# A change to a kernel

A Trainium2 kernel in raw Bass. Each change is traced through the code before it is run; then its result is given, and at the end why.

## The inputs

From the reference program:

~~~python
kernel_name = 'mk_flamingo_gated_d4_seqx_r8_8bc4fb'
~~~

The reference program's inputs, by name, type and shape:

~~~text
x: float32 [16, 128, 256]
ctx_2048: float32 [16, 128, 256]
g_xattn: float32 [4]
g_ffn: float32 [4]
L0_xattn_ssm_kernel: float32 [16, 256]
L0_xattn_D: float32 [16]
L0_ffn_router_w: float32 [64, 256]
L0_ffn_gate_up_proj: float32 [64, 128, 256]
L0_ffn_down_proj: float32 [64, 256, 64]
L0_ffn_shared_gate_w: float32 [64, 256]
L0_ffn_shared_up_w: float32 [64, 256]
L0_ffn_shared_down_w: float32 [256, 64]
L0_ffn_shared_expert_gate_w: float32 [1, 256]
L1_xattn_Wq: float32 [256, 256]
L1_xattn_Wk: float32 [256, 256]
L1_xattn_Wv: float32 [256, 256]
L1_ffn_router_w: float32 [256, 8]
L1_ffn_w1: float32 [8, 256, 1024]
L1_ffn_w2: float32 [8, 512, 256]
L1_ffn_w_gate: float32 [256, 1024]
L1_ffn_w_up: float32 [256, 1024]
L1_ffn_w_down: float32 [1024, 256]
L2_xattn_Wq: float32 [256, 256]
L2_xattn_bq: float32 [256]
L2_xattn_Wkv: float32 [256, 512]
L2_xattn_bkv: float32 [512]
L2_xattn_Wp: float32 [256, 256]
L2_xattn_bp: float32 [256]
L2_ffn_W1: float32 [1024, 256]
L2_ffn_b1: float32 [1024]
L2_ffn_W2: float32 [256, 1024]
L2_ffn_b2: float32 [256]
L2_ffn_s_act1: float32 [1]
L2_ffn_s_act2: float32 [1]
L3_ffn_w1: float32 [1024, 256]
L3_ffn_w2: float32 [256, 1024]
~~~

## The kernel

This version passes the check below. Parts that the changes do not touch are left out, as marked.

~~~python
from contextlib import ExitStack, contextmanager
import numpy as np
import concourse.bass as bass
from concourse import mybir
F32 = mybir.dt.float32
F16 = mybir.dt.float16
BF16 = mybir.dt.bfloat16
ALU = mybir.AluOpType
ACT = mybir.ActivationFunctionType
AXX = mybir.AxisListType.X
P = 128
NB = 16
D = 256
KT = D // P
T = NB * P
# ... lines 16 to 18 left out
def make_shared(nc, ctx, g_xattn, g_ffn):
    sh = Shared()
    def sb(n, shape, dt=F32):
        return ctx.enter_context(nc.sbuf_tensor(n, shape, dt))
# ... lines 23 to 32 left out
    s_load = sh.s_load = nc.alloc_semaphore(name="setup_load")
# ... lines 34 to 58 left out
class Layernorm:
    def __init__(self, nc, ctx, sh, name):
        self.nc, self.sh = nc, sh
        self.s_stats, self.s_mv, self.s_std, self.s_rstd, self.s_norm = (
            nc.alloc_semaphore(name=f"{name}_{x}") for x in ("stats", "mv", "std", "rstd", "norm"))
        self.stats = ctx.enter_context(nc.sbuf_tensor(name + "_stats", [P, NB, 6], F32))
        self.mv = ctx.enter_context(nc.sbuf_tensor(name + "_mv", [P, NB, 2], F32))
        self.std = ctx.enter_context(nc.sbuf_tensor(name + "_std", [P, NB], F32))
        self.rstd = ctx.enter_context(nc.sbuf_tensor(name + "_rstd", [P, NB], F32))
# ... lines 68 to 96 left out
def long_convolution(nc, sh, x, ctx_flip, ctxT_flip, ssm_pad, ssm_D):
    NH, HD = 16, 8
# ... lines 99 to 103 left out
    R = 3 * HD
# ... lines 105 to 110 left out
    with ExitStack() as ctx:
        def sb(n, shape, dt=F32):
            return ctx.enter_context(nc.sbuf_tensor("conv_" + n, shape, dt))
        def sem(n):
            return nc.alloc_semaphore(name="conv_" + n)
# ... lines 116 to 128 left out
        std = sb("std", [P, NB])
        rstd = sb("rstd", [P, NB])
        shift = sb("shift", [P, NB])
        rows = nc.dram_tensor("conv_rows", [4, NB, P, D], F16, kind="Internal").ap()
        gate = sh.gates[:, 0:1]
        S = ctx.enter_context(nc.psum_tensor("conv_S", [P, NS, HG, 512], F32))
# ... lines 135 to 147 left out
        with nc.Block() as block:
# ... lines 149 to 233 left out
            def _(pool):
# ... lines 235 to 239 left out
                def low(c):
# ... lines 241 to 256 left out
            def _(dve):
# ... lines 258 to 270 left out
                def low(c):
# ... lines 272 to 312 left out
            def _(pe):
                def scores(k):
# ... lines 315 to 319 left out
                    for first, last_column in ((0, P), (P, D)):
                        for i in range(HG):
                            at = slice(i * 32, i * 32 + R)
# ... lines 323 to 326 left out
                def values(q):
# ... lines 328 to 334 left out
                    for mt in range(KT):
                        for cg in range(4):
                            k, h = 2 * q + cg % 2, cg * CG + p
                            at = slice(cg * 32, cg * 32 + 32)
# ... lines 339 to 351 left out
class Transposed:
    PAIRS = NB // 2
    def __init__(self, nc, ctx, sh, name, norm=None):
        self.nc, self.sh, self.norm = nc, sh, norm
        self.s_hi, self.s_lo, self.s_T, self.s_even, self.s_odd = (
            nc.alloc_semaphore(name=f"{name}_{n}") for n in ("hi", "lo", "T", "even", "odd"))
# ... lines 358 to 425 left out
class NormTransposed:
    Q = 4
    QUARTERS = NB // Q
    PAIRS = NB // 2
    BANKS = 4
    def __init__(self, nc, ctx, sh, name):
        self.nc, self.sh = nc, sh
        self.s_stats, self.s_mv, self.s_std, self.s_rstd, self.s_shift, self.s_norm, self.s_T, self.s_hi, self.s_lo = (
            nc.alloc_semaphore(name=f"{name}_{x}") for x in ("stats", "mv", "std", "rstd", "shift", "norm", "T", "hi", "lo"))
        self.stats = ctx.enter_context(nc.sbuf_tensor(name + "_stats", [P, NB, 6], F32))
        self.mv = ctx.enter_context(nc.sbuf_tensor(name + "_mv", [P, NB, 2], F32))
        self.std, self.rstd, self.shift = (ctx.enter_context(nc.sbuf_tensor(f"{name}_{x}", [P, NB], F32)) for x in ("std", "rstd", "shift"))
# ... lines 438 to 444 left out
    def vector(self, dve):
# ... lines 446 to 459 left out
        def low(p):
# ... lines 461 to 535 left out
        self.experts, self.top, self.tiles, self.rows, self.chunk = experts, top, tiles, rows, chunk
# ... lines 537 to 539 left out
class ExpertWeights:
    FIRST = 3
    def __init__(self, nc, ctx, sh, m, w, name):
        self.nc, self.sh, self.m, self.w = nc, sh, m, w
        self.n = m.tiles // m.chunk
        self.s_load = [nc.alloc_semaphore(name=f"{name}_load{i}") for i in range(self.n)]
        self.s_hi, self.s_lo = (nc.alloc_semaphore(name=f"{name}_{x}") for x in ("hi", "lo"))
# ... lines 547 to 575 left out
def route(nc, sh, m, hT, load, router, weights_T, name):
    NE = m.experts
    NR = 65 if m is MOE0 else NE
    NL = NE + 8
    with ExitStack() as ctx:
        def sb(n, shape, dt=F32):
            return ctx.enter_context(nc.sbuf_tensor(f"{name}_{n}", shape, dt))
        def sem(n):
            return nc.alloc_semaphore(name=f"{name}_{n}")
# ... lines 585 to 601 left out
        s_load, s_hi, s_lo, s_L, s_d, s_e, s_comb, s_CT, s_ct, s_out, s_Lc = map(sem, (
# ... lines 603 to 646 left out
                def chained(ins):
                    done[0] += 1
                    ins.then_inc(s_d, 1)
                    dve.wait_ge(s_d, done[0])
# ... lines 651 to 683 left out
def experts(nc, sh, m, load, weights_T, gate, name):
# ... lines 685 to 688 left out
    with ExitStack() as ctx:
        def sb(n, shape, dt=F32):
            return ctx.enter_context(nc.sbuf_tensor(f"{name}_{n}", shape, dt))
        def sems2(n):
            return [nc.alloc_semaphore(name=f"{name}_{n}{u}") for u in range(2)]
# ... lines 694 to 699 left out
        G = ctx.enter_context(nc.psum_tensor(name + "_G", [P, 2, CT], F32))
        U = ctx.enter_context(nc.psum_tensor(name + "_U", [P, 2, CT], F32))
        O = ctx.enter_context(nc.psum_tensor(name + "_O", [P, CT // P, D], F32))
        s_wb, s_G, s_U, s_sg, s_t1, s_a, s_hi, s_lo, s_O = map(sems2, ("wb", "G", "U", "sg", "t1", "a", "hi", "lo", "O"))
        s_res = nc.alloc_semaphore(name=name + "_res")
        s_zero = nc.alloc_semaphore(name=name + "_zero")
# ... lines 706 to 723 left out
        with nc.Block() as block:
# ... lines 725 to 785 left out
            def _(pe):
# ... lines 787 to 796 left out
                def down(f, u, n):
                    pe.wait_ge(s_lo[u], n + 1)
                    for t in range(CT // P):
                        for xp, wp in PRODUCTS:
                            last = nc.tensor.matmul(O[:, t, :], ap[:, u, xp, t * P:(t + 1) * P],
                                                    sh.W[:, f, wp, 4 * P:TW], start=False, stop=False,
                                                    skip_group_check=True)
# ... lines 804 to 807 left out
                def chunk(c, weights):
                    up(c, 0, 0, c * uses[0])
                    pe.wait_ge(s_res, c + 1)
                    for bank in range(2):
                        nc.tensor.matmul(O[:, 2 * bank:2 * bank + 2, :], zero[:, 0:P], zero[:, :], start=True, stop=False,
                                         skip_group_check=True)
# ... lines 814 to 830 left out
class LoadSplit:
    def __init__(self, nc, ctx, items, name):
        self.nc, self.items = nc, items
        self.s_load = [nc.alloc_semaphore(name=f"{name}_load{i}") for i in range(len(items))]
        self.s_hi = nc.alloc_semaphore(name=name + "_hi")
# ... lines 836 to 849 left out
def rms_attention(nc, sh, ctxT, weights, gate, clear):
    NH, HD = 32, 8
    SLOT = 32
# ... lines 853 to 860 left out
    with ExitStack() as ctx:
        def sb(n, shape, dt=F32, where=ctx):
            return where.enter_context(nc.sbuf_tensor("rms_" + n, shape, dt))
        def sem(n):
            return nc.alloc_semaphore(name="rms_" + n)
# ... lines 866 to 871 left out
        s_n, s_hi, s_lo, s_vx, s_zero = map(sem, ("n", "hi", "lo", "vx", "zero"))
# ... lines 873 to 886 left out
        with ExitStack() as inner:
# ... lines 888 to 930 left out
            with nc.Block() as block:
# ... lines 932 to 939 left out
                def _(pe):
                    pe.wait_ge(s_wqd, 1)
                    pe.wait_ge(s_wkvd, 1)
                    for t in range(NB):
                        at = slice(t * P, (t + 1) * P)
# ... lines 945 to 1021 left out
        on = sb("on", [P, 2, NH // 2, HD])
        TT = ctx.enter_context(nc.psum_tensor("rms_TT", [P, NG, P], F16))
        S = ctx.enter_context(nc.psum_tensor("rms_S", [P, 2, 2, HALF, P], F32))
        O = ctx.enter_context(nc.psum_tensor("rms_O", [P, 2, HALF, P], F32))
# ... lines 1026 to 1030 left out
        with nc.Block() as block:
# ... lines 1032 to 1039 left out
            def _(pe):
# ... lines 1041 to 1052 left out
                def scores(n):
# ... lines 1054 to 1058 left out
                    for i in range(HALF):
                        for jj in range(2):
                            g, j = r // 2 * HALF + i, r % 2 * 2 + jj
                            last = nc.tensor.matmul(S[:, n % 2, jj, i, :], kT[j * SLOT:(j + 1) * SLOT, t % 2, g, :],
                                                    qT[j * SLOT:(j + 1) * SLOT, t % 2, g, :], start=True, stop=True,
                                                    skip_group_check=True)
                    last.then_inc(s_S, 1)
                def values(t, half):
# ... lines 1067 to 1071 left out
                    for i in range(HALF):
                        for j in range(GH):
                            at = slice(j * SLOT, (j + 1) * SLOT)
# ... lines 1075 to 1176 left out
MAGIC = 1.5 * 2.0 ** 23
SLOT_TILE = 256
SLOT_TILES = 2 * T // SLOT_TILE + 7
def sparse_mixture(nc, sh, w, router, xs_rows, ys_rows, gate, name):
    NE, NT, NS = 8, 40, 8
# ... lines 1182 to 1186 left out
    with ExitStack() as ctx:
        def sb(n, shape, dt=F32):
            return ctx.enter_context(nc.sbuf_tensor(f"{name}_{n}", shape, dt))
        def sem(n):
            return nc.alloc_semaphore(name=f"{name}_{n}")
# ... lines 1192 to 1195 left out
        std = sb("std", [P, NB])
        rstd = sb("rstd", [P, NB])
# ... lines 1198 to 1212 left out
        before = sb("before", [P, NE, NE])
# ... lines 1214 to 1218 left out
        ones = sb("ones", [P, P], F16)
# ... lines 1220 to 1226 left out
        O = ctx.enter_context(nc.psum_tensor(name + "_O", [P, 4, D], F32))
# ... lines 1228 to 1243 left out
        def slots(i):
            return divmod(i - FIRST, 2)
# ... lines 1246 to 1254 left out
        with nc.Block() as block:
# ... lines 1256 to 1344 left out
            def _(dve):
# ... lines 1346 to 1363 left out
                nc.vector.tensor_tensor(rwp[:, 1, :, :], rw[:, :, :], rwp[:, 0, :, :], ALU.subtract).then_inc(s_rlo, 1)
                for p in range(NB // 2):
                    if p + 1 < NB // 2:
                        normalise(p + 1)
                    dve.wait_ge(s_T, 2 * p + 2)
# ... lines 1369 to 1376 left out
                nc.vector.tensor_tensor(shifted[:, :, :], L[:, :, 0:NE], top8[:, :, 0:1].to_broadcast([P, NB, NE]), ALU.subtract).then_inc(s_sh, 1)
# ... lines 1378 to 1383 left out
                def positions():
                    wide = [P, NB, NE]
# ... lines 1386 to 1399 left out
                    nc.vector.tensor_scalar(slot[:, 0, :], sums[:, 4, :], -1.0, None, ALU.add).then_inc(s_idx, 1)
                    nc.vector.tensor_scalar(slot[:, 1, :], sums[:, 2, :], -1.0, None, ALU.add).then_inc(s_idx, 1)
                def owners():
                    wide = [P, SLOT_TILES, NE]
# ... lines 1404 to 1406 left out
                    nc.vector.tensor_scalar(owner_i[:, :], owner[:, :], -1.0, 4.0, ALU.add, ALU.mult).then_inc(s_own, 1)
# ... lines 1408 to 1419 left out
                def output(c):
                    x = sh.X[:, 4 * c:4 * c + 4, :]
                    nc.vector.scalar_tensor_tensor(out=x, in0=O[:, :, :], scalar=gate, in1=x, op0=ALU.mult, op1=ALU.add).then_inc(s_res, 1)
                    dve.wait_ge(s_res, c + 1)
                def combine(k):
# ... lines 1425 to 1428 left out
                    nc.vector.scalar_tensor_tensor(out=sh.X[:, t, :], in0=sh.H[:, t, :], scalar=wj[:, j, t:t + 1], in1=sh.X[:, t, :],
                                                   op0=ALU.mult, op1=ALU.add).then_inc(s_comb, 1)
# ... lines 1431 to 1478 left out
            def _(pe):
                def transposes(t):
                    pe.wait_ge(s_lo, t + 1)
# ... lines 1482 to 1486 left out
                    last.then_inc(s_T, 1)
# ... lines 1488 to 1496 left out
                def positions():
                    pe.wait_ge(s_M, 1)
                    pe.wait_ge(s_const, 3)
                    nc.tensor.matmul(CP[:, 0:NB * NE], tri[:, :], taken16[:, :, :].rearrange("p t e -> p (t e)"), start=True, stop=False,
                                     skip_group_check=True)
                    for t in range(NB):
                        n = NB - t
                        last = nc.tensor.matmul(CP[:, (t + 1) * NE:(NB + 1) * NE].rearrange("p (n e) -> p n e", e=NE), ones[:, :],
                                                taken16[:, t:t + 1, :].to_broadcast([P, n, NE]), start=False, stop=t == NB - 1,
                                                skip_group_check=True)
# ... lines 1507 to 1516 left out
                def up_slots(i, out, base, first):
                    s, pair = slots(i)
                    for half in range(2):
                        n = 0
                        f = first + 2 * pair + half
                        for wp, xp in PRODUCTS:
                            for k in range(KT):
                                last = nc.tensor.matmul(out[:, half * SLOT_TILE:(half + 1) * SLOT_TILE],
                                                        W[:, bass.ds(f, 1), wp, base + k * P:base + (k + 1) * P],
                                                        xs[:, s % 3, xp * KT + k, :], start=n == 0, stop=n == 5, skip_group_check=True)
# ... lines 1527 to 1529 left out
                def up(i):
                    if dense(i):
                        pe.wait_ge(s_wlo, shared(i)[1] + 1)
                    elif slots(i)[1] == 0:
                        s = slots(i)[0]
# ... lines 1535 to 1539 left out
                    for which, freed, ready, base in ((0, s_sg, s_G, 0), (2, s_a, s_U, 2 * P)):
                        out = gu[:, which + i % 2, :]
# ... lines 1542 to 1545 left out
                        else:
                            last = up_slots(i, out, base, owner_of[slots(i)[0]] + NS)
                        last.then_inc(ready, 1)
                def down_dense(i):
# ... lines 1550 to 1554 left out
                    for sub in range(4):
                        for n, (xp, wp) in enumerate(PRODUCTS):
                            last = nc.tensor.matmul(O[:, sub, :], ap[:, i % 2, xp, sub * P:(sub + 1) * P], W[:, f, wp, 4 * P:TW],
                                                    start=f == 0 and n == 0 and sub % 2 == 0, stop=f == NS - 1 and n == 2,
                                                    skip_group_check=True)
                    return last
                def down_slots(i):
                    s, pair = slots(i)
# ... lines 1563 to 1567 left out
                    for half in range(2):
                        f = owner_of[s] + (NS + 2 * pair + half)
                        for sub in range(2):
                            lo = half * SLOT_TILE + sub * P
                            for n, (xp, wp) in enumerate(PRODUCTS):
                                last = nc.tensor.matmul(O[:, s % 2 * 2 + sub, :], ap[:, i % 2, xp, lo:lo + P], W[:, bass.ds(f, 1), wp, 4 * P:TW],
                                                        start=pair == half == sub == n == 0, stop=pair == 1 and half == 1 and n == 2,
                                                        skip_group_check=True)
# ... lines 1576 to 1581 left out
                pe.wait_ge(s_rlo, 1)
# ... lines 1583 to 1593 left out
class TokensTransposed:
    def __init__(self, nc, ctx, sh, name, ints, ready):
        self.nc, self.sh, self.ints, self.ready = nc, sh, ints, ready
        self.s_T, self.s_read = (nc.alloc_semaphore(name=f"{name}_{n}") for n in ("T", "read"))
        self.TP = ctx.enter_context(nc.psum_tensor(name + "_TP", [P, 2, 4, P], F32))
    def scalar(self, act):
        act.sem_inc(self.s_read, 2)
        with act.Fori(0, NB // 4) as four:
            for i in range(4):
                t = four * 4 + i
                act.wait_ge(self.s_T, t + 1)
                self.nc.scalar.activation(self.sh.hT[:, 0, :, bass.ds(t * P, P)], self.TP[:, i % 2, 0:KT, :], ACT.Copy).then_inc(self.s_read, 1)
    def tensor(self, pe):
        pe.wait_ge(self.ready, 1)
        with pe.Fori(0, NB // 4) as four:
            for i in range(4):
# ... lines 1610 to 1614 left out
                last.then_inc(self.s_T, 1)
class QuantisedWeights:
# ... lines 1617 to 1619 left out
        def sb(n, shape, dt=F32):
            return ctx.enter_context(nc.sbuf_tensor("qf_" + n, shape, dt))
# ... lines 1622 to 1628 left out
    def prepare(self, ctx):
        nc = self.nc
        def sb(n, shape, dt=F32):
            return ctx.enter_context(nc.sbuf_tensor("qf_" + n, shape, dt))
# ... lines 1633 to 1635 left out
        self.s_load, self.s_am, self.s_amx, self.s_c, self.s_w = (
            nc.alloc_semaphore(name="qf_" + n) for n in ("load", "am", "amx", "wchain", "weights"))
    def load(self, sp):
# ... lines 1639 to 1642 left out
        sp.dma_start(self.b2[:, :], a["qf_b2"].partition_broadcast(P)).then_inc(self.s_load, 16)
        sp.dma_start(self.sa[:, 0:1], a["qf_s1"].partition_broadcast(P)).then_inc(self.s_load, 16)
        sp.dma_start(self.sa[:, 1:2], a["qf_s2"].partition_broadcast(P)).then_inc(self.s_load, 16)
# ... lines 1646 to 1649 left out
        self.chained = chain_on(dve, self.s_c)
# ... lines 1651 to 1656 left out
        nc, chained, c, sa, rsa, sw = self.nc, self.chained, self.c, self.sa, self.rsa, self.sw
# ... lines 1658 to 1665 left out
    def hidden_bias(self, dve):
        nc, chained, c, b = self.nc, self.chained, self.c, self.b1
        chained(nc.vector.tensor_scalar(b[:, :], b[:, :], c[:, 2:3], MAGIC, ALU.mult, ALU.add))
        chained(nc.vector.tensor_scalar(b[:, :], b[:, :], MAGIC, 2.0 ** 31 - 1, ALU.subtract, ALU.min))
        chained(nc.vector.tensor_scalar(b[:, :], b[:, :], -2.0 ** 31, c[:, 0:1], ALU.max, ALU.mult))
        chained(nc.vector.tensor_scalar(b[:, :], b[:, :], self.rsa[:, 1:2], None, ALU.mult))
    def output_bias(self, dve):
        nc, chained, c, b = self.nc, self.chained, self.c, self.b2
        chained(nc.vector.tensor_scalar(b[:, :], b[:, :], c[:, 3:4], MAGIC, ALU.mult, ALU.add))
        chained(nc.vector.tensor_scalar(b[:, :], b[:, :], MAGIC, 2.0 ** 31 - 1, ALU.subtract, ALU.min))
        chained(nc.vector.tensor_scalar(b[:, :], b[:, :], -2.0 ** 31, None, ALU.max))
    def divided(self, dve, i):
        f = (self.f1, self.f2)[i]
        self.chained(self.nc.vector.tensor_scalar(f[:, :], f[:, :], self.rsw[:, i:i + 1], MAGIC, ALU.mult, ALU.add))
    def integers(self, dve, i):
        f, w = (self.f1, self.f2)[i], (self.w1, self.w2)[i]
        self.nc.vector.tensor_scalar(w[:, :], f[:, :], MAGIC, None, ALU.subtract).then_inc(self.s_w, 1)
def quantised_attention(nc, sh, a, gate, next_weights, next_gate):
    NH, HD = 16, 16
    SLOT = 2 * HD
# ... lines 1686 to 1688 left out
    with ExitStack() as ctx:
        def sb(n, shape, dt=F32, where=ctx):
            return where.enter_context(nc.sbuf_tensor("qa_" + n, shape, dt))
        def sem(n):
            return nc.alloc_semaphore(name="qa_" + n)
        qT = sb("qT", [P, NG, T], F16)
        kT = sb("kT", [P, NG, T], F16)
        V = sb("V", [P, NB, D], BF16)
        sq = sb("sq", [P, NB, NH])
        wp = sb("wp", [P, 2, KT * D], F16)
        Q, PAIRS = 4, NB // 2
        with ExitStack() as inner:
            cf = sb("cf", [P, KT, T], F32, inner)
# ... lines 1702 to 1710 stand in the diff
            sk, rk, rq = (sb(x, [P, NB, NH], F32, inner) for x in ("sk", "rk", "rq"))
            Z = sb("Z", [P, 3, 2 * D], F32, inner)
            stack = sb("stack", [P, NB, NH, SLOT], F16, inner)
            ints = sb("ints", [P, KT, T], F16, inner)
            sv = sb("sv", [P, KT], F32, inner)
            rsv = sb("rsv", [P, KT], F32, inner)
            next_weights.prepare(inner)
            vT = cf
            HT = inner.enter_context(nc.psum_tensor("qa_hT_TP", [P, 2, KT, 2, P], F32))
            QP = inner.enter_context(nc.psum_tensor("qa_QP", [P, 2, 2, D], F32))
            VP = inner.enter_context(nc.psum_tensor("qa_VP", [P, 2, 512], F32))
# ... lines 1722 to 1731 stand in the diff
            def columns(c):
                return slice(c * Q * P, (c + 1) * Q * P)
            def target(part, p):
                return sh.hT[:, part, :, 2 * p * P:(2 * p + 2) * P]
            def turned(p):
                return HT[:, p % 2, :, :, :].rearrange("p k i q -> p k (i q)")
            def head_group(t, g):
                return stack[:, t, g * GH:(g + 1) * GH, :].rearrange("p h s -> p (h s)")
            def by_head(tile):
                return tile.rearrange("p (h d) -> p h d", d=HD)
            def slots(p, j):
                return stack[:, 2 * p:2 * p + 2, :, j * HD:(j + 1) * HD].rearrange("p t h s -> p (t h) s")
            def of_pair(scales, p):
                return scales[:, 2 * p:2 * p + 2, :].rearrange("p t h -> p (t h)")
            wide = [P, 2 * NH, HD]
            with nc.Block() as block:
                @block.sync
                def _(sp):
# ... lines 1750 to 1757 stand in the diff
                    sp.dma_start(wqf[:, :], a["qa_wq"]).then_inc(s_wq, 16)
                    sp.dma_start(bv[:, :], a["qa_bv"]).then_inc(s_wv, 16)
                    sp.dma_start(bp[:, :], a["qa_bp"].partition_broadcast(P)).then_inc(s_wp, 16)
                    sp.dma_start(wpf[:, :], a["qa_wp"]).then_inc(s_wp, 16)
                    next_weights.load(sp)
                @block.gpsimd
                def _(pool):
                    def context_low(c):
                        pool.wait_ge(s_chi, c + 1)
                        nc.gpsimd.tensor_tensor(cT[:, 1, :, columns(c)], cf[:, :, columns(c)], cT[:, 0, :, columns(c)], ALU.subtract).then_inc(s_clo, 1)
# ... lines 1768 to 1791 stand in the diff
                    for t in range(NB):
                        nc.gpsimd.tensor_tensor(sh.X[:, t, :], sh.X[:, t, :], bp[:, :], ALU.add).then_inc(s_x, 1)
                    for p in range(PAIRS):
                        pool.wait_ge(s_qi, p + 1)
                        nc.gpsimd.tensor_copy(slots(p, 1), slots(p, 0)).then_inc(s_qdup, 1)
                @block.tensor
                def _(pe):
                    def project(p, which, parts, w, done):
# ... lines 1800 to 1807 stand in the diff
                                    last = nc.tensor.matmul(out, parts[:, xp, k, t * P:(t + 1) * P], w[:, wp_, k * D:(k + 1) * D],
                                                            start=False, stop=n == 5, skip_group_check=True)
                                    n += 1
                        last.then_inc(done, 1)
                    def keys(p):
                        pe.wait_ge(s_clo, p // 2 + 1)
                        if p >= 2:
                            pe.wait_ge(s_evk, p - 1)
                        project(p, 1, cT, wk, s_mmk)
                    def queries(p):
                        pe.wait_ge(s_lo, p + 1)
                        if p >= 2:
                            pe.wait_ge(s_evq, p - 1)
                        project(p, 0, sh.hT, wq, s_mmq)
                    def values(n):
                        m, c = divmod(n, Q)
                        if n >= 2:
                            pe.wait_ge(s_evv, n - 1)
# ... lines 1826 to 1831 left out
                        last.then_inc(s_mmv, 1)
                    def rows_turned(p):
                        pe.wait_ge(s_norm, 2 * p + 2)
                        if p >= 2:
                            pe.wait_ge(s_lo, p - 1)
# ... lines 1837 to 1839 left out
                        last.then_inc(s_T, 1)
# ... lines 1841 to 1845 left out
                    def keys_turned(p):
                        pe.wait_ge(s_klo, p + 1)
# ... lines 1848 to 1850 left out
                    def values_turned(p):
                        pe.wait_ge(s_vi, 1)
                        pe.wait_ge(s_tk, PAIRS)
                        if p >= 2:
                            pe.wait_ge(s_tv, p - 1)
                        for i in range(2):
                            for m in range(KT):
                                last = nc.tensor.transpose(TR[:, p % 2, i * KT + m, :], ints[:, m, (2 * p + i) * P:(2 * p + i + 1) * P], sh.identh[:, :])
                        last.then_inc(s_Tv, 1)
                    def queries_turned(p):
                        pe.wait_ge(s_qdup, p + 1)
                        pe.wait_ge(s_tv, PAIRS)
# ... lines 1863 to 1869 stand in the diff
                        keys(p)
                    pe.wait_ge(s_wvlo, 1)
                    for p in range(PAIRS):
                        values(p)
                        rows_turned(p)
                    pe.wait_ge(s_wqlo, 1)
                    pe.wait_ge(s_evk, PAIRS)
                    queries(0)
                    queries(1)
                    for p in range(PAIRS):
                        keys_turned(p)
                    for p in range(PAIRS):
                        values_turned(p)
                    for p in range(PAIRS):
                        if p + 2 < PAIRS:
# ... lines 1885 to 1887 left out
                def _(act):
                    def weights_high(parts, source, ready, n, hi):
                        act.wait_ge(ready, n)
                        nc.scalar.activation(parts[:, 0, :], source[:, :], ACT.Copy).then_inc(hi, 1)
                    def context_high(c):
                        act.wait_ge(s_c[c], 16)
                        nc.scalar.activation(cT[:, 0, :, columns(c)], cf[:, :, columns(c)], ACT.Copy).then_inc(s_chi, 1)
                    def deviations(c):
                        nc.scalar.activation(std[:, quarter(c)], sh.mv[:, quarter(c), 1], ACT.Sqrt, bias=sh.eps[:, 0:1]).then_inc(s_std, 1)
# ... lines 1897 to 1902 stand in the diff
                        nc.scalar.activation(vT[:, m, columns(c)], VP[:, n % 2, :], ACT.Identity, bias=bv[:, m:m + 1]).then_inc(s_evv, 1)
                    def high(p):
                        act.wait_ge(s_T, p + 1)
                        nc.scalar.activation(target(0, p), turned(p), ACT.Copy).then_inc(s_hi, 1)
                    pairs = kT[:, :, :].rearrange("p g (b c r) -> p g b c r", c=P, r=2)
                    def keys_turned(p):
                        act.wait_ge(s_Tk, p + 1)
# ... lines 1910 to 1919 left out
                                             TR[:, p % 2, :, :].rearrange("p (i g) q -> p i g q", i=2), ACT.Copy).then_inc(s_tq, 1)
                    for c in range(Q):
                        deviations(c)
                    weights_high(wk, wkf, s_wk, 16, s_wkhi)
                    for c in range(Q):
                        context_high(c)
                    weights_high(wv, wvf, s_wv, 32, s_wvhi)
# ... lines 1927 to 1932 stand in the diff
                            normalise(PAIRS + 2 * p)
                            normalise(PAIRS + 2 * p + 1)
                        high(p)
                    for p in range(PAIRS):
                        keys_turned(p)
                    for p in range(PAIRS):
                        values_turned(p)
                    act.wait_ge(s_wps, KT)
                    nc.scalar.activation(wp[:, 0, :], wpf[:, :], ACT.Copy).then_inc(s_wphi, 1)
                    for p in range(PAIRS):
                        queries_turned(p)
                @block.vector
                def _(dve):
                    chained = chain_on(dve, s_chain)
                    def scales(c):
                        dve.wait_ge(s_std, c + 1)
                        nc.vector.reciprocal(rstd[:, quarter(c)], std[:, quarter(c)]).then_inc(s_rstd, 1)
                        dve.wait_ge(s_rstd, c + 1)
                        nc.vector.scalar_tensor_tensor(out=shift[:, quarter(c)], in0=sh.mv[:, quarter(c), 0], scalar=-1.0, in1=rstd[:, quarter(c)],
                                                       op0=ALU.mult, op1=ALU.mult).then_inc(s_shift, 1)
                    def low(p):
                        dve.wait_ge(s_hi, p + 1)
                        nc.vector.tensor_tensor(target(1, p), turned(p), target(0, p), ALU.subtract).then_inc(s_lo, 1)
                    def divided(p, scales_, inverse, floor, freed):
                        psum = by_head(QP[:, p % 2, :, :].rearrange("p i d -> p (i d)"))
                        flat, inv = of_pair(scales_, p), of_pair(inverse, p)
                        chained(nc.vector.tensor_reduce(out=flat, in_=psum, axis=AXX, op=ALU.max, apply_absolute_value=True))
                        chained(nc.vector.tensor_scalar(flat, flat, 1.0 / 127.0, floor, ALU.mult, ALU.max))
                        chained(nc.vector.reciprocal(inv, flat))
                        nc.vector.tensor_tensor(by_head(Z[:, p % 3, :]), psum, inv.unsqueeze(2).to_broadcast(wide), ALU.mult).then_inc(freed, 1)
                        dve.wait_ge(freed, p + 1)
                    def keys(p):
                        dve.wait_ge(s_mmk, p + 1)
                        if p >= 3:
# ... lines 1967 to 1974 stand in the diff
                            dve.wait_ge(s_klo, PAIRS)
                        divided(p, sq, rq, 4e-8, s_evq)
                        z = Z[:, p % 3, :]
                        dve.wait_ge(s_Tk, p + 1)
                        nc.vector.tensor_scalar(slots(p, 0), by_head(z), MAGIC, MAGIC, ALU.add, ALU.subtract).then_inc(s_qi, 1)
                    def value_integers():
                        dve.wait_ge(s_evv, PAIRS)
# ... lines 1982 to 1985 left out
                        for m in range(KT):
                            last = nc.vector.tensor_scalar(vT[:, m, :], vT[:, m, :], rsv[:, m:m + 1], MAGIC, ALU.mult, ALU.add)
                        chained(last)
                        nc.vector.tensor_scalar(ints[:, :, :], vT[:, :, :], MAGIC, None, ALU.subtract).then_inc(s_vi, 1)
                    for c in range(Q):
                        scales(c)
                    for p in range(PAIRS):
                        keys(p)
                    next_weights.start(dve)
                    low(0)
                    next_weights.magnitudes(dve, 0)
                    low(1)
                    next_weights.magnitudes(dve, 1)
                    low(2)
                    dve.wait_ge(s_wp, 32)
                    nc.vector.tensor_scalar(bp[:, :], bp[:, :], gate, None, ALU.mult).then_inc(s_bp, 1)
                    low(3)
                    next_weights.scales(dve, next_gate)
                    low(4)
                    next_weights.divided(dve, 0)
                    low(5)
                    next_weights.integers(dve, 0)
                    next_weights.hidden_bias(dve)
                    low(6)
                    next_weights.output_bias(dve)
                    low(7)
# ... lines 2012 to 2014 left out
                    for p in range(PAIRS):
# ... lines 2016 to 2037 left out
        scores = sb("scores", [P, RING, T])
        U8, U16 = mybir.dt.uint8, mybir.dt.uint16
        e8 = sb("e8", [P, RING, T], U8)
# ... lines 2041 to 2051 left out
        with ExitStack() as pctx:
            S = pctx.enter_context(nc.psum_tensor("qa_S", [P, BANKS, QW], F32))
            OY = pctx.enter_context(nc.psum_tensor("qa_OY", [P, 2, NH * HD], F32))
            O, Y = OY[:, 0, :], OY[:, 1, :]
# ... lines 2056 to 2060 left out
            with nc.Block() as block:
# ... lines 2062 to 2069 left out
                def _(pool):
                    def scaled(t):
# ... lines 2072 to 2074 left out
                        nc.gpsimd.tensor_tensor(o, o, inv[:, t % 2, :].unsqueeze(2).to_broadcast([P, NH, HD]), ALU.mult).then_inc(s_scaled, 1)
# ... lines 2076 to 2082 left out
                    def residual(t):
                        pool.wait_ge(s_y, t + 1)
                        nc.gpsimd.tensor_tensor(sh.X[:, t, :], sh.X[:, t, :], y[:, :], ALU.add).then_inc(s_out, 1)
# ... lines 2086 to 2099 left out
                def _(pe):
                    def quarters(a_pass, chosen):
# ... lines 2102 to 2104 left out
                        rows = slice(j * SLOT, (j + 1) * SLOT)
                        for i in chosen:
                            last = nc.tensor.matmul(S[:, banks[i], :], qT[rows, g, t * P:(t + 1) * P], kT[rows, g, parts[i] * QW:(parts[i] + 1) * QW],
# ... lines 2108 to 2132 left out
                    def projected(t, part):
                        if part == 0:
                            pe.wait_ge(s_olo, t + 1)
                        for n in range(3 * KT):
                            (x, w), m = PRODUCTS[n // KT], n % KT
                            last = nc.tensor.matmul(Y[:, part * P:(part + 1) * P], o16[:, x, m, :], wp[:, w, m * D + part * P:m * D + (part + 1) * P],
                                                    start=n == 0, stop=n == 3 * KT - 1)
                        if part:
# ... lines 2141 to 2219 left out
    def chained(ins):
        done[0] += 1
        ins.then_inc(s, 1)
        eng.wait_ge(s, done[0])
    return chained
def quantised_ffn(nc, sh, weights, next_buffers):
# ... lines 2226 to 2231 left out
    with ExitStack() as ctx:
        def sb(n, shape, dt=F32):
            return ctx.enter_context(nc.sbuf_tensor("qf_" + n, shape, dt))
        def sem(n):
            return nc.alloc_semaphore(name="qf_" + n)
        stats = sb("stats", [P, NB, 6])
        mv = sb("mv", [P, NB, 2])
        std, rstd, scale, shift = (sb(x, [P, NB]) for x in ("std", "rstd", "scale", "shift"))
        ones = sb("ones", [1, P])
        Z = sb("Z", [P, 2, Q, D])
# ... lines 2242 to 2247 left out
        O = ctx.enter_context(nc.psum_tensor("qf_O", [P, 2, Q, D], F32))
        (s_ones, s_stats, s_mv, s_std, s_rstd, s_scale, s_shift, s_norm, s_Z, s_ints, s_TI, s_hT, s_H, s_r, s_z, s_hq, s_D, s_O, s_res) = map(sem, (
# ... lines 2250 to 2252 left out
        with nc.Block() as block:
            @block.gpsimd
            def _(pool):
                nc.gpsimd.memset(ones[:, :], 1.0).then_inc(s_ones, 1)
                next_buffers.fill(pool)
            @block.tensor
            def _(pe):
# ... lines 2260 to 2291 left out
                pe.wait_ge(s_ones, 1)
# ... lines 2293 to 2306 left out
            def _(act):
                def deviations(q):
                    act.wait_ge(s_mv, (q + 1) * Q)
                    nc.scalar.activation(std[:, quarter(q)], mv[:, quarter(q), 1], ACT.Sqrt, bias=sh.eps[:, 0:1]).then_inc(s_std, 1)
                def normalise(t):
                    act.wait_ge(s_shift, t // Q + 1)
# ... lines 2313 to 2387 left out
class TernaryWeights:
# ... lines 2389 to 2394 left out
    def prepare(self, ctx):
        nc, F, NF = self.nc, self.F, self.NF
        def sb(n, shape, dt=F32):
            return ctx.enter_context(nc.sbuf_tensor("tf_" + n, shape, dt))
        def sem(n):
            return nc.alloc_semaphore(name="tf_" + n)
# ... lines 2401 to 2428 left out
        self.chained = chain_on(dve, self.s_c)
    def first_scales(self, dve):
        nc, chained = self.nc, self.chained
        dve.wait_ge(self.s_f1, 16)
        chained(nc.vector.tensor_reduce(out=self.s1[:, :], in_=self.f1[:, :, :], axis=AXX, op=ALU.add, apply_absolute_value=True))
# ... lines 2434 to 2436 left out
        nc, chained = self.nc, self.chained
# ... lines 2438 to 2452 left out
        nc, chained = self.nc, self.chained
        dve.wait_ge(self.s_f2, 16)
        chained(nc.vector.tensor_reduce(out=self.s2[:, :], in_=self.f2[:, :, :], axis=AXX, op=ALU.add, apply_absolute_value=True))
# ... lines 2456 to 2459 left out
        nc, chained = self.nc, self.chained
# ... lines 2461 to 2467 left out
class CausalBuffers:
    SLOT, CW, NH, HD = 64, 32, 16, 16
# ... lines 2470 to 2472 left out
        def sb(n, shape, dt=F32):
            return ctx.enter_context(nc.sbuf_tensor("ca_" + n, shape, dt))
# ... lines 2475 to 2493 left out
def causal_attention(nc, sh, a, gate, next_weights, buffers):
    NH, HD = 16, 16
    SLOT = 64
# ... lines 2497 to 2504 left out
    with ExitStack() as ctx:
        def sb(n, shape, dt=F32):
            return ctx.enter_context(nc.sbuf_tensor("ca_" + n, shape, dt))
        def sem(n):
            return nc.alloc_semaphore(name="ca_" + n)
# ... lines 2510 to 2513 left out
        std = sb("std", [P, NB])
        rstd = sb("rstd", [P, NB])
        shift = sb("shift", [P, NB])
# ... lines 2517 to 2523 left out
        on = sb("on", [P, NH, HD])
# ... lines 2525 to 2528 left out
        O = ctx.enter_context(nc.psum_tensor("ca_O", [P, CG, P], F32))
# ... lines 2530 to 2538 left out
        with nc.Block() as block:
# ... lines 2540 to 2694 left out
            def _(pe):
# ... lines 2696 to 2713 left out
                def masked(out, side, r, rows_used, left, right, done):
                    for j in range(2):
                        nc.tensor.matmul(out[:, j, :, :], sh.ident16[:, :], mask[:, side, :, :], start=True, stop=False, skip_group_check=True)
                    for i in range(HALF):
                        for j in range(2):
                            rows = slice(j * SLOT, j * SLOT + rows_used)
# ... lines 2720 to 2781 left out
def ternary_ffn(nc, sh, weights, gate, out):
# ... lines 2783 to 2786 left out
    with ExitStack() as ctx:
        def sb(n, shape, dt=F32):
            return ctx.enter_context(nc.sbuf_tensor("tf_" + n, shape, dt))
        def sem(n):
            return nc.alloc_semaphore(name="tf_" + n)
        stats = sb("stats", [P, NB, 6])
        mv = sb("mv", [P, NB, 2])
        std, rstd, shift, am, inv1, ra = (sb(x, [P, NB]) for x in ("std", "rstd", "shift", "am", "inv1", "ra"))
        am2, inv2, ra2, ga2 = (sb(x, [P, NB]) for x in ("am2", "inv2", "ra2", "ga2"))
        magic = sb("magic", [P, 1])
        Z = sb("Z", [P, NB, D])
# ... lines 2798 to 2806 left out
        O = ctx.enter_context(nc.psum_tensor("tf_O", [P, 2, D], F32))
# ... lines 2808 to 2813 left out
        with nc.Block() as block:
# ... lines 2815 to 2827 left out
            def _(pe):
# ... lines 2829 to 2854 left out
                def down(t):
# ... lines 2856 to 2858 left out
                    for f in range(NF):
                        last = nc.tensor.matmul(O[:, t % 2, :], gT[:, t % 2, f, :], w2[:, f, :], start=f == 0, stop=f == NF - 1,
                                                skip_group_check=True)
# ... lines 2862 to 2990 left out
    before = nc.snapshot_sems()
# ... lines 2992 to 3036 left out
    I = gu.shape[1] // 2
# ... lines 3038 to 3088 left out
~~~

## The check

Each version is built for the chip and then run in the instruction-level simulator with its race detector on. The run must end, and the outputs must be finite and agree with the reference within bounds. A version can fail by a data race, a semaphore race, a deadlock, NaN or inf, wrong values, a read of memory that it has not written, or a refusal by the build. The simulator fills memory that was never written with NaN and refuses most reads of bytes that still belong to an earlier tile.

## Change 1, to the kernel above

~~~diff
--- before.py
+++ after.py
@@ -1702,9 +1702,10 @@
             cT = sb("cT", [P, 2, KT, T], F16, inner)
             wqf, wkf, wvf, wpf = (sb(x, [P, KT * D], F32, inner) for x in ("wqf", "wkf", "wvf", "wpf"))
             wq, wk, wv = (sb(x, [P, 2, KT * D], F16, inner) for x in ("wq", "wk", "wv"))
-            rows = sb("rows", [1, 2, D], F32, inner)
-            rows16 = sb("rows16", [1, 2, 2, D], F16, inner)
-            ones = sb("ones", [1, P], F16, inner)
+            LOWER = P // 4
+            rows = sb("rows", [2 * LOWER, 2, D], F32, inner)
+            rows16 = sb("rows16", [2 * LOWER, 2, D], F16, inner)
+            ones = sb("ones", [2 * LOWER, P], F16, inner)
             bp = sb("bp", [P, D], F32, inner)
             bv = sb("bv", [P, KT], F32, inner)
             std, rstd, shift = (sb(x, [P, NB], F32, inner) for x in ("std", "rstd", "shift"))
@@ -1722,10 +1723,10 @@
             TR = inner.enter_context(nc.psum_tensor("qa_TR", [P, 2, 8, P], F16))
             s_c = [sem(f"c{c}") for c in range(Q)]
             (s_wk, s_wv, s_wq, s_wp, s_b, s_chi, s_clo, s_wkhi, s_wvhi, s_wqhi, s_wklo, s_wvlo, s_wqlo, s_ones, s_rhi, s_rlo, s_bp,
-             s_std, s_rstd, s_shift, s_norm, s_T, s_hi, s_lo, s_mmk, s_mmq, s_mmv, s_evk, s_evq, s_evv, s_chain, s_kz, s_khi, s_klo, s_qi, s_qdup,
+             s_std, s_rstd, s_shift, s_norm, s_T, s_hi, s_lo, s_mmk, s_mmq, s_mmv, s_evk, s_evq, s_evv, s_chain, s_kz, s_ky, s_khi, s_klo, s_qi, s_qdup,
              s_vi, s_Tk, s_tk, s_Tv, s_tv, s_Tq, s_tq, s_sv, s_wps, s_wphi, s_wpl, s_x) = map(sem, (
                  "wk", "wv", "wq", "wp", "b", "chi", "clo", "wkhi", "wvhi", "wqhi", "wklo", "wvlo", "wqlo", "ones", "rhi", "rlo", "bp",
-                 "std", "rstd", "shift", "norm", "T", "hi", "lo", "mmk", "mmq", "mmv", "evk", "evq", "evv", "chain", "kz", "khi", "klo", "qi", "qdup",
+                 "std", "rstd", "shift", "norm", "T", "hi", "lo", "mmk", "mmq", "mmv", "evk", "evq", "evv", "chain", "kz", "ky", "khi", "klo", "qi", "qdup",
                  "vi", "Tk", "tk", "Tv", "tv", "Tq", "tq", "sv", "wps", "wphi", "wpl", "x"))
             def quarter(c):
                 return slice(c * Q, (c + 1) * Q)
@@ -1750,8 +1751,10 @@
                     cols = a["ctxT"].rearrange("p (k n) -> p k n", k=KT)
                     sp.dma_start(wkf[:, :], a["qa_wk"]).then_inc(s_wk, 16)
                     sp.dma_start(cf[:, :, columns(0)], cols[:, :, columns(0)]).then_inc(s_c[0], 16)
-                    sp.dma_start(rows[:, 0, :], a["qa_bq"].partition_broadcast(1)).then_inc(s_b, 16)
-                    sp.dma_start(rows[:, 1, :], a["qa_bk"].partition_broadcast(1)).then_inc(s_b, 16)
+                    sp.wait_ge(s_ones, 1)
+                    for at in (0, LOWER):
+                        sp.dma_start(rows[at:at + 1, 0, :], a["qa_bq"].partition_broadcast(1)).then_inc(s_b, 16)
+                        sp.dma_start(rows[at:at + 1, 1, :], a["qa_bk"].partition_broadcast(1)).then_inc(s_b, 16)
                     for c in range(1, Q):
                         sp.dma_start(cf[:, :, columns(c)], cols[:, :, columns(c)]).then_inc(s_c[c], 16)
                     sp.dma_start(wvf[:, :], a["qa_wv"]).then_inc(s_wv, 16)
@@ -1768,24 +1771,30 @@
                     def weights_low(parts, source, hi, lo):
                         pool.wait_ge(hi, 1)
                         nc.gpsimd.tensor_tensor(parts[:, 1, :], source[:, :], parts[:, 0, :], ALU.subtract).then_inc(lo, 1)
-                    def key_halves(p):
+                    def key_scaled(p):
                         y = by_head(Z[:, p % 3, :])
                         pool.wait_ge(s_kz, p + 1)
-                        nc.gpsimd.tensor_copy(slots(p, 0), y).then_inc(s_khi, 1)
+                        nc.gpsimd.tensor_tensor(y, y, of_pair(sk, p).unsqueeze(2).to_broadcast(wide), ALU.mult).then_inc(s_ky, 1)
+                    def key_low(p):
                         pool.wait_ge(s_khi, p + 1)
-                        nc.gpsimd.tensor_tensor(slots(p, 1), y, slots(p, 0), ALU.subtract).then_inc(s_klo, 1)
+                        nc.gpsimd.tensor_tensor(slots(p, 1), by_head(Z[:, p % 3, :]), slots(p, 0), ALU.subtract).then_inc(s_klo, 1)
+                    nc.gpsimd.memset(rows[:, :, :], 0.0).then_inc(s_ones, 1)
                     nc.gpsimd.memset(ones[:, :], 1.0).then_inc(s_ones, 1)
                     weights_low(wk, wkf, s_wkhi, s_wklo)
-                    pool.wait_ge(s_b, 32)
-                    nc.gpsimd.tensor_copy(rows16[:, 0, :, :], rows[:, :, :]).then_inc(s_rhi, 1)
+                    pool.wait_ge(s_b, 64)
+                    nc.gpsimd.tensor_copy(rows16[:, :, :], rows[:, :, :]).then_inc(s_rhi, 1)
                     pool.wait_ge(s_rhi, 1)
-                    nc.gpsimd.tensor_tensor(rows16[:, 1, :, :], rows[:, :, :], rows16[:, 0, :, :], ALU.subtract).then_inc(s_rlo, 1)
+                    low = slice(LOWER, 2 * LOWER)
+                    nc.gpsimd.tensor_tensor(rows16[low, :, :], rows[low, :, :], rows16[low, :, :], ALU.subtract).then_inc(s_rlo, 1)
                     for c in range(Q):
                         context_low(c)
                     weights_low(wv, wvf, s_wvhi, s_wvlo)
                     weights_low(wq, wqf, s_wqhi, s_wqlo)
                     for p in range(PAIRS):
-                        key_halves(p)
+                        key_scaled(p)
+                        if p:
+                            key_low(p - 1)
+                    key_low(PAIRS - 1)
                     next_weights.greatest(pool)
                     pool.wait_ge(s_norm, NB)
                     pool.wait_ge(s_bp, 1)
@@ -1800,8 +1809,7 @@
                         for i in range(2):
                             t = 2 * p + i
                             out = QP[:, p % 2, i, :]
-                            for part in range(2):
-                                nc.tensor.matmul(out, ones[0:1, :], rows16[0:1, part, which, :], start=part == 0, stop=False, skip_group_check=True)
+                            nc.tensor.matmul(out, ones[:, :], rows16[:, which, :], start=True, stop=False, skip_group_check=True)
                             n = 0
                             for xp, wp_ in PRODUCTS:
                                 for k in range(KT):
@@ -1863,7 +1871,7 @@
                         if p >= 2:
                             pe.wait_ge(s_tq, p - 1)
                         stack_turned(p, s_Tq)
-                    pe.wait_ge(s_ones, 1)
+                    pe.wait_ge(s_ones, 2)
                     pe.wait_ge(s_rlo, 1)
                     pe.wait_ge(s_wklo, 1)
                     for p in range(PAIRS):
@@ -1897,6 +1905,9 @@
                     def normalise(t):
                         act.wait_ge(s_shift, t // Q + 1)
                         nc.scalar.activation(sh.H[:, t, :], sh.X[:, t, :], ACT.Identity, bias=shift[:, t:t + 1], scale=rstd[:, t:t + 1]).then_inc(s_norm, 1)
+                    def key_high(p):
+                        act.wait_ge(s_ky, p + 1)
+                        nc.scalar.activation(slots(p, 0), by_head(Z[:, p % 3, :]), ACT.Copy).then_inc(s_khi, 1)
                     def value_columns(n):
                         m, c = divmod(n, Q)
                         act.wait_ge(s_mmv, n + 1)
@@ -1927,6 +1938,8 @@
                     weights_high(wq, wqf, s_wq, 16, s_wqhi)
                     for t in range(PAIRS):
                         normalise(t)
+                    for p in range(PAIRS):
+                        key_high(p)
                     for p in range(PAIRS):
                         value_columns(p)
                         if p < PAIRS // 2:
@@ -1967,8 +1980,7 @@
                             dve.wait_ge(s_klo, p - 2)
                         divided(p, sk, rk, 1e-8, s_evk)
                         z = Z[:, p % 3, :]
-                        chained(nc.vector.tensor_scalar(z, z, MAGIC, MAGIC, ALU.add, ALU.subtract))
-                        nc.vector.tensor_tensor(by_head(z), by_head(z), of_pair(sk, p).unsqueeze(2).to_broadcast(wide), ALU.mult).then_inc(s_kz, 1)
+                        nc.vector.tensor_scalar(z, z, MAGIC, MAGIC, ALU.add, ALU.subtract).then_inc(s_kz, 1)
                     def queries(p):
                         dve.wait_ge(s_mmq, p + 1)
                         if p < 3:
~~~

### Trace

1. Hunks in order.
- 1702: `rows` becomes [64, 2, 256] fp32, `rows16` [64, 2, 256] fp16, `ones` [64, 128] fp16; `LOWER` = 32.
- 1722: new semaphore `s_ky`.
- 1750: SP waits `s_ones` >= 1, then four bias DMAs into partitions 0 and 32 of `rows`, each +16 on `s_b`.
- 1768: Pool's `key_halves` splits into `key_scaled` (in place on `Z`, reads `sk`, incs `s_ky`) and `key_low`; a new memset of `rows` incs `s_ones`; `s_b` wait 64; `rows16` written whole, then partitions 32 to 63 again; the key loop is skewed by one.
- 1800: one bias matmul over 64 partitions into `QP[:, p % 2, i, :]`.
- 1863: PE waits `s_ones` >= 2.
- 1897, 1927: ACT gains `key_high`, which writes `slots(p, 0)` and incs `s_khi`; its loop stands before `value_columns`.
- 1967: DVE drops the multiply by `sk`; the rounding op incs `s_kz`.

2. Names and shapes. The tuple and the string list both gain `ky` after `kz`, so they stay aligned. `rows` stays 2048 bytes per partition, `rows16` falls from 2048 to 1024, `ones` stays 256: no growth. The matmul contracts over 64 partitions from partition 0 on both operands, with output [128, 256]. The Pool subtract has all three operands at partition 32, in SBUF. `key_high` is an SBUF fp32 to fp16 Copy of shape [128, 32, 16], the same form as `weights_high`.

3. Bias values. After the memset and DMAs, `rows` holds b in partitions 0 and 32 and zero elsewhere. The copy gives hi = fp16(b) in both; the subtract over `low` replaces partition 32 by b - hi and leaves 33 to 63 at 0 - 0. The ones matmul sums hi + lo, which is what the two removed matmuls summed. All 64 partitions of `rows16` are written before `s_rlo`. `start=True` for `i` = 1 clears the bank's bits after the `i` = 0 group has finished in PE order, and the data stays; the following `start=False` matmuls add onto the columns just written.

4. `s_ones` now has two producers, both on Pool:
`nc.gpsimd.memset(rows[:, :, :], 0.0).then_inc(s_ones, 1)`
`nc.gpsimd.memset(ones[:, :], 1.0).then_inc(s_ones, 1)`
No wait stands between them. `pe.wait_ge(s_ones, 2)` needs both, so it is unambiguous. `sp.wait_ge(s_ones, 1)` is meant for the first. Could the second increment be the one that meets it? The Trainium skill, "GPSIMD Engine Reference", says an instruction completes only when all eight cores are done, with the writes landed; "TensorE: Matmul & The Clock Gate" calls GPSIMD strict FIFO per Q7 core. Both memsets cover partitions 0 to 63, so cores 0 to 3 each work through `rows` first and `ones` second. The same GPSIMD page warns that consecutive Pool instructions are no barrier between cores, but that concerns reading another core's partitions; here each core passes the first memset before the second, so the all-core completion of the second is reached after every core has left the first. Neither page states in words that the increments land in issue order, so some doubt stays on this wait. It is followed further in step 9.

5. Bias DMAs. Four increments of 16 make 64, and `pool.wait_ge(s_b, 64)` is the full count, so no partial sum meets it. The four destinations are disjoint. The memset reaches Pool's copy through `s_ones`, SP's issue and `s_b`. `pool.wait_ge(s_rhi, 1)` orders the in-place subtract after the copy. SP's new wait depends on Pool's first printed instruction, which waits on nothing, so the later loads are only delayed.

6. Key pipeline on `Z[:, p % 3, :]`. The chain for pair p: DVE `divided` writes Z and waits `freed`; rounding incs `s_kz`; Pool `key_scaled` waits `s_kz` >= p + 1 and incs `s_ky`; ACT `key_high` waits `s_ky` >= p + 1 and incs `s_khi`; Pool `key_low` waits `s_khi` >= p + 1 and incs `s_klo`.
- p = 0: slot 0, waits 1, 1, 1; `key_low(0)` is issued after `key_scaled(1)`, which touches slot 1.
- p = 3: DVE rewrites slot 0 after `dve.wait_ge(s_klo, p - 2)` = 1, that is `key_low(0)`, which itself followed ACT's read of slot 0.
- p = 7: slot 1, DVE waits `s_klo` >= 5, `key_low(4)`, the last reader of slot 1. The trailing `key_low(PAIRS - 1)` brings `s_klo` to 8.
Pool's own read of Z after its in-place multiply is ordered through `s_ky` and `s_khi`. `sk` is written by chained DVE ops before the `s_kz` increment, and each pair has its own columns. The removed `chained` wait guarded the DVE multiply only, which is gone. In `queries`, `if p < 3: dve.wait_ge(s_klo, PAIRS)` covers the reuse of Z. PE's `keys_turned` waits `s_klo` >= p + 1, which implies `key_high(p)`. Each of these semaphores has one kind of producer, and every Pool producer sits behind its own wait.

7. Does moving `key_high` ahead of `value_columns` close a cycle? ACT order: `deviations`, weights and context highs, `normalise(0..7)`, `key_high(0..7)`, then values. `key_high(7)` needs `key_scaled(7)`, which needs DVE `keys(7)`, which needs `s_mmk` >= 8 and `s_klo` >= 5. PE runs all eight `keys(p)` before `values`; they wait on `s_clo` (Pool `context_low`, ahead of the key loop) and `s_evk` >= p - 1 (DVE `divided(p - 2)`). PE `keys(7)` needs `divided(5)`, which needs `key_low(2)`, which needs `key_high(2)` and stands after `key_scaled(3)`; that needs DVE `keys(3)`, needing `key_low(0)`, issued after `key_scaled(1)`. Followed from one DVE `keys` to the next, every dependency points to a lower pair. Pool's `weights_low(wq, ...)` needs `s_wqhi`, raised by ACT before `normalise`; `normalise` needs DVE `scales`, which precede `keys`. PE's `values(p)` waits `s_evv` only after its keys are issued, and ACT reaches `value_columns` once `key_high(7)` is done. The order is acyclic.

8. Rounding. The product round(z) times `sk` is fp32 on Pool as it was on DVE. The high half now comes from ACT's cast; the low half is y minus whatever was stored, so a different rounding of hi is absorbed by lo.

9. Weighing. Shapes, values, slot reuse and the wait graph all close on printed lines. The riskiest new access is the bias DMA writing `rows[at:at + 1, ...]` over the memset, closed by `sp.wait_ge(s_ones, 1)`, given per-core FIFO and all-core completion. If the race detector lets the two unseparated Pool increments arrive in either order, that wait is reported as a semaphore race at the start of the block; this is the only fault in view, and it is possible rather than certain. The forecast is a pass, with a semaphore race on `s_ones` as the alternative.

Verdict before the run: it passes the check (chance of passing: 66 in 100).

### Result

The version failed with a data race.

~~~text
RaceCondition: Serialization hazard (Pool instruction with Q7 core 0 reading SBUF partitions 32-47 then Pool instruction with Q7 core 2 reading SBUF partitions 32-47): the earlier instruction is Pool instruction #276 and engine Pool is only synchronized with Pool instructions through #275 when the current instruction issues; two Q7 cores both reading, or both writing, the same 16 SBUF partitions at the same time can corrupt data and hang the Pool engine (seen on trn2 hardware). Make the Pool engine wait for the earlier instruction's completion before it issues the current one.
Earlier instruction:
I-17997 :  PL TensorTensor wait:S[qa_rhi]>=1 out=[dt.float16@qa_rows16_set+16384:[[512, 32], [1, 512]]] in=[dt.float32@qa_rows_set+16384:[[512, 32], [1, 512]], dt.float16@qa_rows16_set+16384:[[512, 32], [1, 512]]] op=AluOpType.subtract  update:S[qa_rlo]++1
Current instruction:
I-17999 :  PL TensorTensor wait:S[qa_chi]>=1 out=[dt.float16@qa_cT_set+4096:[[8192, 128], [2048, 2], [1, 512]]] in=[dt.float32@qa_cf_set:[[4096, 128], [2048, 2], [1, 512]], dt.float16@qa_cT_set:[[8192, 128], [2048, 2], [1, 512]]] op=AluOpType.subtract  update:S[qa_clo]++1
~~~

## Trying a fix

The earlier instruction is the `rows16[low, :, :]` subtract, Pool #276. Its operands start at partition 32 (offset 16384 is row 32 at 512 elements per row) and span 32 partitions. Q7 cores are counted from that start, so core 0 takes 32-47. The current instruction is `context_low(0)` over 128 partitions, where core 2 takes 32-47. Between them Pool waits only on `s_chi`, an ACT increment; its own progress is known through #275, the copy behind `s_rhi`. The change's `low = slice(LOWER, 2 * LOWER)` introduced the shifted start. As the message puts it, a repair is to make Pool wait for the subtract's completion before `context_low(0)`. `pool.wait_ge(s_rlo, 1)` directly after the subtract does so; starting at partition 0 would destroy the high row. No other printed Pool compute operand in this block starts off partition 0.

~~~diff
--- before.py
+++ after.py
@@ -1787,4 +1787,5 @@
                     low = slice(LOWER, 2 * LOWER)
                     nc.gpsimd.tensor_tensor(rows16[low, :, :], rows[low, :, :], rows16[low, :, :], ALU.subtract).then_inc(s_rlo, 1)
+                    pool.wait_ge(s_rlo, 1)
                     for c in range(Q):
                         context_low(c)
~~~

The subtract is the only increment of `s_rlo`, so the count 1 means #276 has completed on every core, and `context_low(0)` then issues behind it. Before the subtract, the `s_rhi` wait already covers the copy. The new wait rests on an instruction Pool has already issued, so it adds no cycle, and no memory grows. The remaining risk is a later fault in the key pipeline or in Pool work from left-out lines that the first message hid; the traced slot reuse makes that small. Chance of passing: 87 in 100.

The patched version passed the check.

The run confirms that the wait on `s_rlo` closes the reported hazard and that no second fault shows in the simulator; the patched version was not run on a chip. The patch cures the fault and keeps the whole change. It gives up only the overlap of the subtract with the start of `context_low(0)` on Pool. The printed code shows no other place to mend.

## Why change 1 failed

The deciding rule comes from the message: two Q7 cores may not both read, or both write, the same 16 partitions at once, whichever tensors they touch. The Trainium skill, "GPSIMD Engine Reference", agrees that consecutive Pool instructions are no barrier between cores.

Before the change `rows` had one partition, 0, which core 0 served in the subtract and in `context_low(0)` alike, hence in order. The message says that the overlap can corrupt data and hang the Pool engine, as seen on trn2.

The trace in hindsight. Step 2 passed the faulty line with "The Pool subtract has all three operands at partition 32, in SBUF", checking only that the starts match. Step 5 examined one neighbour, "`pool.wait_ge(s_rhi, 1)` orders the in-place subtract after the copy", and no step set the subtract against the instruction after it; step 7 names `context_low` only as the producer behind `s_clo`. In the failing version the only printed wait on `s_rlo` is on PE.

Step 4 cited the warning about Q7 cores, narrowed it to "reading another core's partitions", and applied it only to the memsets, which start at partition 0. The mapping of cores to partitions was never questioned for an offset start.

Step 9's "the only fault in view" ranked a doubt on `s_ones` that the patched version keeps and that the run did not report. That wait is safe if the second increment is ordered after the first, which step 4 had argued core by core. The claim in step 9 that "the wait graph all close on printed lines" was false, because no wait for the subtract's completion stood between the subtract and `context_low(0)`.

To carry over. When a change moves the start partition of a GpSimd compute instruction, check it against the Pool instructions before and after it that may still overlap it, even those on other tensors. Where different Q7 cores would both read, or both write, the same 16 partitions, Pool must know that the earlier instruction has completed before it issues the later one; a Pool wait on the earlier one's completion semaphore gives that.
